# A change to a kernel

A Trainium2 kernel in raw Bass. Each change is traced through the code before it is run; then its result is given, and at the end why.

## The inputs

The reference program's inputs, by name, type and shape:

~~~text
x: float32 [16, 64, 256]
ctx_2048: float32 [16, 64, 256]
_lenS2: int32 [16]
mask_BxS2_bk0: bool [16, 64]
mask_BxS2_ik0: int32 [16, 64]
g_xattn: float32 [4]
g_ffn: float32 [4]
L0_xattn_w_q: float32 [256, 256]
L0_xattn_b_q: float32 [256]
L0_xattn_w_k: float32 [256, 256]
L0_xattn_b_k: float32 [256]
L0_xattn_w_v: float32 [256, 256]
L0_xattn_b_v: float32 [256]
L0_xattn_w_k_img: float32 [256, 256]
L0_xattn_b_k_img: float32 [256]
L0_xattn_w_v_img: float32 [256, 256]
L0_xattn_b_v_img: float32 [256]
L0_xattn_w_o: float32 [256, 256]
L0_xattn_b_o: float32 [256]
L0_xattn_g_q: float32 [256]
L0_xattn_g_k: float32 [256]
L0_xattn_g_k_img: float32 [256]
L0_ffn_A: float32 [8, 64, 256]
L0_ffn_B: float32 [8, 256, 64]
L0_ffn_Wr: float32 [8, 256]
L0_ffn_br: float32 [8]
L1_ffn_gate_w: float32 [16, 256]
L1_ffn_expert_gate_up: float32 [16, 352, 256]
L1_ffn_expert_down: float32 [16, 256, 176]
L1_ffn_shared_gate_up: float32 [1408, 256]
L1_ffn_shared_down: float32 [256, 704]
L1_ffn_shared_gate_vec: float32 [1, 256]
L2_xattn_Wq: float32 [256, 256]
L2_xattn_bq: float32 [256]
L2_xattn_Wk: float32 [256, 256]
L2_xattn_bk: float32 [256]
L2_xattn_Wv: float32 [256, 256]
L2_xattn_bv: float32 [256]
L2_xattn_Wo: float32 [256, 256]
L2_xattn_bo: float32 [256]
L2_xattn_ln_gamma: float32 [256]
L2_xattn_ln_beta: float32 [256]
L2_xattn_residual_scale: float32 []
L2_ffn_W1: float32 [1024, 256]
L2_ffn_W2: float32 [256, 1024]
L2_ffn_W3: float32 [1024, 256]
L3_xattn_Wq: float32 [256, 256]
L3_xattn_Wk: float32 [256, 256]
L3_xattn_Wv: float32 [256, 256]
L3_ffn_gate_w: float32 [32, 256]
L3_ffn_gate_bias: float32 [32]
L3_ffn_fc1_w: float32 [128, 256]
L3_ffn_fc2_w: float32 [256, 128]
L3_ffn_w1: float32 [32, 128, 128]
L3_ffn_w2: float32 [32, 128, 128]
L3_ffn_shared_up_w: float32 [512, 256]
L3_ffn_shared_down_w: float32 [256, 512]
~~~

## The kernel

This version passes the check below. Parts that the changes do not touch are left out, as marked.

~~~python
from contextlib import ExitStack, contextmanager
import numpy as np
import concourse.bass as bass
from concourse import mybir
F32 = mybir.dt.float32
BF16 = mybir.dt.bfloat16
F16 = mybir.dt.float16
F32R = mybir.dt.float32r
I32 = mybir.dt.int32
U8 = mybir.dt.uint8
ALU = mybir.AluOpType
ACT = mybir.ActivationFunctionType
AX = mybir.AxisListType
P = 128
B, S, D = 16, 64, 256
TOK = B * S
NT = TOK // P
KC = D // P
BT = P // S
HALF = 512
NL = 8
BIG = 3.0e38
NEG = -1.0e30
# ... lines 24 to 33 left out
ROWS = [("bq0", D), ("bk0", D), ("bv0", D), ("bo0", D), ("gq0", D), ("gk0", D), ("br0", E0),
        ("bv2", D), ("bo2", D), ("gamma2", D), ("beta2", D), ("bias3", E3), ("rs2", 1), ("gates", 8),
        ("first8", E0), ("lower4", G3 * G3)]
EARLY = [("wk0", KC * D), ("wq0", KC * D), ("wv0", KC * D), ("wo0", KC * D), ("ident", P), ("pair", 2), ("quad", 4)]
LATE = [("A0", KC * E0 * R0), ("B0", (E0 * R0 // P) * D), ("wr0", KC * E0), ("gate1", KC * (E1 + 1)),
# ... lines 39 to 42 left out
PIECES = -(-B * 272 // HALF) + KC * TOK // HALF
STEPS = 7
def columns(pack):
    at, out = 0, {}
    for name, n in pack:
        out[name] = (at, n)
        at += n
    return out, at
RCOL, RN = columns(ROWS)
ECOL, EN = columns(EARLY)
LCOL, LN_ = columns(LATE)
# ... lines 54 to 56 left out
class Chain:
    def __init__(self, eng, sem):
        self.eng, self.sem, self.n, self.i, self.per = eng, sem, 0, None, 0
    def value(self):
        return self.n if self.i is None else self.i * self.per + self.n
    def link(self, ins):
        ins.then_inc(self.sem, 1)
        self.n += 1
        self.eng.wait_ge(self.sem, self.value())
    @contextmanager
    def loop(self, start, end, per):
        base = self.n
        with self.eng.Fori(start, end) as i:
            self.i, self.per, self.n = i, per, base - start * per
            yield i
            assert self.n == base - start * per + per, (self.n, base, start, per)
        self.i, self.n = None, base + (end - start) * per
def flamingo_kernel(nc, x_in, ctx_in, ctxT_in, rows_in, early_in, late_in, w1_in, w2_in, w3_in,
                    mask1_in, mask2_in, identb_in, sel0_in, sel1_in, sel3_in, out):
    with ExitStack() as stack:
        def sb(name, shape, dt=F32):
            return stack.enter_context(nc.sbuf_tensor(name, shape, dt))
        def sem(name):
            return stack.enter_context(nc.semaphore(name))
        def sb_twice(name, shape):
            with nc.sbuf_tensor(name, shape, F32) as full:
                pass
            return full, sb(name + "_r", shape, F32R)
        x = sb("x", [P, NT, D])
        xn, xn_r = sb_twice("xn", [P, NT, D])
        xT = sb("xT", [P, KC, TOK])
        ctx = sb("ctx", [P, NT, D])
        ctxT = sb("ctxT", [P, KC, TOK])
        qT, qT_r = sb_twice("qT", [P, KC, TOK])
        k_tok = qT[:, :, :].rearrange("p c (t n) -> p (c t) n", n=D)
        q_tok = xn
# ... lines 93 to 95 left out
        rows = sb("rows", [P, RN])
        early = sb("early", [P, EN])
        late = sb("late", [P, LN_])
        wring = sb("wring", [P, 2, W1COLS])
        sbuf_s = sb("act_s", [P, 2, HALF])
        sbuf_t = sb("mid_t", [P, 2, HALF])
        junk, oN = sbuf_t[:, 0, :].rearrange("p (a n) -> p a n", a=2), sbuf_t[:, 1, :].rearrange("p (a n) -> p a n", a=2)
        sbuf_h, hid_r = sb_twice("hid_h", [P, 2, HALF])
        oT = sbuf_h[:, 1, :].rearrange("p (a n) -> p a n", a=2)
        gT = sb("gT", [3 * E3, TOK], BF16)
        identb = sb("identb", [P, P], BF16)
        sel0 = sb("sel0", [3 * E0, E0 * R0], BF16)
# ... lines 108 to 117 left out
        ve = sb("ve", [P, NT])
        cr = sb("cr", [P, HALF])
        ss, ssv = (cr[:, n * NT * 32:(n + 1) * NT * 32].rearrange("p (t n) -> p t n", t=NT) for n in range(2))
        ssr = sb("ssr", [P, NT, 32])
# ... lines 122 to 126 left out
        SCR = 18 * NT * E3
# ... lines 128 to 134 left out
        g3 = kpair[:, SCR + 7 * NT * E3:SCR + 9 * NT * E3].bitcast(BF16)[:, 0:NT * 3 * E3]
        cm = kpair[:, 7168:7168 + HALF].bitcast(I32)
        ps = stack.enter_context(nc.psum_tensor("ps", [P, 8, 512], F32))
        def E(name):
            a, n = ECOL[name]
            return early[:, a:a + n]
        def L(name):
            a, n = LCOL[name]
            return late[:, a:a + n]
        def R(name):
            a, n = RCOL[name]
            return rows[:, a:a + n]
        def kc(ap):
            return ap.rearrange("p (k n) -> p k n", k=KC)
        ident = E("ident")
        piece_own = kpair[:, 7168 + HALF:7168 + 2 * HALF]
        w2h = kpair[:, 0:C2 * D]
        s3 = probs_r[:, :, :].rearrange("p a n -> p (a n)")
        s5 = kpair_r[:, 4096:8192]
        W_ = W1COLS
        WH, WL, HH = ({l: r[:, a:b].rearrange("p (c n) -> p c n", c=2) for l, r in ((3, s3), (5, s5))}
                      for a, b in ((0, 2 * W_), (2 * W_, 4 * W_), (4 * W_, 4 * W_ + 2 * HALF)))
        HL = hid_r
        XH = qT_r
        XL = {3: xn_r[:, :, :].rearrange("p t n -> p (t n)").rearrange("p (c n) -> p c n", c=KC),
              5: kpair_r[:, 0:KC * TOK].rearrange("p (c n) -> p c n", c=KC)}
        W7 = [probs_r[:, n, 0:2 * 512].rearrange("p (c n) -> p c n", c=2) for n in range(2)]
        H7 = [k_[:, 0:4 * HALF].rearrange("p (c n) -> p c n", c=4) for k_ in (kpair, kpair_r)]
        HH7 = kpair_r[:, 4 * HALF:8 * HALF].rearrange("p (c n) -> p c n", c=4)
        yT = qT
        Kp = kpair[:, 0:KC * B * 2 * S].rearrange("p (c b h s) -> p c b h s", c=KC, b=B, h=2)
        Kq = kpair[:, :].bitcast(F16).rearrange("p (i c b m s) -> p i c b m s", i=2, c=KC, b=B, m=4)
        k16 = probs[:, 1, :].bitcast(F16).rearrange("p (i c n) -> p i c n", i=2, c=KC)
        q16 = qT[:, :, :].rearrange("p c n -> p (c n)").bitcast(F16).rearrange("p (i c n) -> p i c n", i=2, c=KC)
        Vp = vpair[:, 0:B * 272].rearrange("p (b j h e) -> p b j h e", b=B, j=8, h=2)
        Vq = vpair[:, 0:B * 288].rearrange("p (b j h e) -> p b j h e", b=B, j=16, h=2)
        def tok(t):
            return slice(t * P, (t + 1) * P)
        s_x, s_ctxT, s_early, s_rows, s_late, s_misc, s_out = map(sem, (
            "x_landed", "ctxT_landed", "early_landed", "rows_landed", "late_landed", "misc_landed", "out_stored"))
        s_dve, s_pool = sem("dve_chain"), sem("pool_chain")
        s_cst = sem("consts_ready")
        s_tanh = sem("tanh_ready")
        ln_var, ln_rstd, ln_xn, ln_Tfull, ln_xT = map(sem, (
            "ln_variance", "ln_rstd", "ln_normed", "ln_transposed", "ln_xT"))
        w2_bf, w2_mm, w2_ev = sem("w2_butterfly"), sem("w2_hadamard"), sem("w2_ready")
        class Named(dict):
            def __init__(self, prefix):
                super().__init__()
                self.prefix = prefix
            def __missing__(self, name):
                self[name] = sem(self.prefix + name)
                return self[name]
        A = {l: Named(f"attention{l}_") for l in (0, 4, 6)}
        a2 = Named("attention2_")
        Fs = {l: Named(f"ffn{l}_") for l in (1, 3, 5, 7, 8)}
        s_lat, s_latE = sem("lat_full"), sem("lat_ready")
        s_vq = sem("vq_cleared")
        s_piece = sem("piece_step")
        s_sel3 = sem("sel3_landed")
        block = stack.enter_context(nc.Block())
        FF = {1: 8, 3: 2 * C1, 5: 2 * C2, 7: 2 * E3, 8: 2 * C3S}
        def down_weights(l, i, c):
            if l == 3:
                return wring[:, c, W2COLS:W1COLS]
            return L("w2f")[:, bass.ds(i * (2 * D) + c * D, D)]
        def mask_keys(half, multiply, done):
            bs = slice(half * 8, half * 8 + 8)
            for h in range(4):
                for i in range(2):
                    ins = multiply(Kq[:, i, :, bs, h, :],
                                   k16[:, i, :, half * HALF:(half + 1) * HALF].rearrange("p c (b s) -> p c b s", s=S),
                                   E("quad")[:, h:h + 1])
            ins.then_inc(done, 1)
        @block.sync
        def _(sp):
            sp.dma_start(early[:, :], early_in).then_inc(s_early, 16)
            sp.dma_start(ctxT[:, :, :], ctxT_in).then_inc(s_ctxT, 16)
            sp.dma_start(rows[:, :], rows_in.partition_broadcast(P)).then_inc(s_rows, 16)
            sp.dma_start(late[:, :], late_in).then_inc(s_late, 16)
            for dst, src in ((identb[:, :], identb_in), (sel0[:, :], sel0_in), (sel1[:, :], sel1_in),
                             (m8[:, :, :], mask1_in), (mraw[:, :], mask2_in),
                             (ctx[:, :, :], ctx_in)):
                sp.dma_start(dst, src).then_inc(s_misc, 16)
            for l, w, cols, chunks in ((3, w1_in, W1COLS, C1), (5, w2_in, W2COLS, C2), (7, w3_in, 2 * W3COLS, E3 // 2)):
                f = Fs[l]
                if l > 3:
                    before = Fs[l - 2]
                    sp.wait_ge(before["up_lo"], C1 if l == 5 else C2)
                    if l == 5:
                        sp.wait_ge(before["down_lo"], C1)
                        sp.dma_start(sel3, sel3_in).then_inc(s_sel3, 16)
                for c in range(2):
                    sp.dma_start(wring[:, c, 0:cols], w[c]).then_inc(f[f"land{c}"], 16)
                with sp.Fori(1, chunks // 2) as i:
                    for c in range(2):
                        if l == 7:
                            sp.wait_ge(Fs[5]["up_lo"], i * 2 + (C2 + c - 1))
                            sp.wait_ge(Fs[5]["down_lo"], i * 2 + (C2 + c - 1))
                        else:
                            sp.wait_ge(f["up_lo"], i * 2 + (c - 1))
                        if l == 3:
                            sp.wait_ge(f["down_lo"], i * 2 + (c - 1))
                        sp.dma_start(wring[:, c, 0:cols], w[bass.ds(i * 2 + c, 1)].rearrange("o p n -> (o p) n")
                                     ).then_inc(f[f"land{c}"], 16)
            for t in range(NT):
                sp.wait_ge(Fs[8]["resid"], NT + t + 1)
                sp.dma_start(out[:, t, :], x[:, t, :]).then_inc(s_out, 16)
            sp.wait_ge(s_out, 16 * NT)
        @block.gpsimd
        def _(pool):
            ch = Chain(pool, s_pool)
            pool.dma_start(x[:, :, :], x_in).then_inc(s_x, 16)
            pool.memset(mhalf[:, 0:16], -0.5).then_inc(s_cst, 1)
            ones = mhalf[:, 16:17]
            ch.link(pool.memset(mhalf[:, 16:32], 1.0))
            def block_diagonal(v, e, first):
                if first:
                    pool.memset(vpair[:, :], 0.0).then_inc(s_cst, 1)
                else:
                    ch.link(pool.memset(vpair[:, :], 0.0))
                if first:
                    pool.wait_ge(s_cst, 2)
                for h in range(2):
                    pool.memset(v[h * S:(h + 1) * S, :, :, h, e:e + 1].rearrange("p b j e -> p b (j e)"), 1.0).then_inc(
                        s_cst if first else s_vq, 1)
                    pool.wait_ge(*((s_cst, 3 + h) if first else (s_vq, 1 + h)))
            block_diagonal(Vp, 16, True)
            def rsqrt(out_ap, tmp, src, mul, eps, n, done):
                ch.link(pool.tensor_scalar(tmp, src, mul, eps, ALU.mult, ALU.add))
                pool.tensor_tensor(out_ap, tmp, mhalf[:, 0:n], ALU.pow).then_inc(done, 1)
            def ln(l):
                for t in range(NT):
                    pool.wait_ge(ln_var, NT * l + t + 1)
                    rsqrt(rstd[:, t:t + 1], ve[:, t:t + 1], mv[:, t, 1:2], 1.0, 1e-5, 1, ln_rstd)
            def rms_0(first):
                for q in range(2):
                    pool.wait_ge(A[0]["ss"], first + 4 * q + 4)
                    r = slice(4 * q, 4 * q + 4)
                    rsqrt(ssr[:, first // NT, r], ssv[:, first // NT, r], ss[:, first // NT, r], 1.0 / D, 1e-6, 4,
                          A[0]["rms"])
            def split_weights(l, chunks, first=True, others=True):
                f = Fs[l]
                def one(c, at, down):
                    pool.wait_ge(f["up_hi"], at + 1)
                    pool.tensor_tensor(WL[l][:, c, 0:W2COLS], wring[:, c, 0:W2COLS], WH[l][:, c, 0:W2COLS],
                                       ALU.subtract).then_inc(f["up_lo"], 1)
                    pool.wait_ge(f["up_lo"], at + 1)
                    pool.wait_ge(f["down_hi"], at + 1)
                    pool.tensor_tensor(WL[l][:, c, W2COLS:W1COLS], down, WH[l][:, c, W2COLS:W1COLS],
                                       ALU.subtract).then_inc(f["down_lo"], 1)
                    pool.wait_ge(f["down_lo"], at + 1)
# ... lines 287 to 293 left out
            def squares_6(buf, first):
                for t in range(NT):
                    pool.wait_ge(A[6]["raw"], first + t + 1)
                    if first + t >= 2:
                        pool.wait_ge(A[6]["sum"], first + t - 1)
                    pool.tensor_tensor(junk[:, t % 2, :], buf[:, t, :], buf[:, t, :], ALU.mult).then_inc(A[6]["sq"], 1)
# ... lines 300 to 302 left out
            for l in range(1, NL):
# ... lines 304 to 318 left out
                if l == 1:
                    pool.wait_ge(s_late, 16)
                    pool.wait_ge(A[0]["sc_full"], 4 * NT)
                    src, dst = L("w2f"), w2h
# ... lines 323 to 330 left out
                if l == 3:
                    for k in range(4):
                        pool.wait_ge(Fs[3]["x_hi"], k + 1)
                        q = slice(k * D, (k + 1) * D)
                        pool.tensor_tensor(XL[3][:, :, q], xT[:, :, q], XH[:, :, q], ALU.subtract).then_inc(
                            Fs[3]["x_lo"], 1)
# ... lines 337 to 339 left out
                    for h in range(2):
                        r = slice(h * S, (h + 1) * S)
                        for j in range(8):
                            bias = R("bv2")[r, h * (D // 2) + 16 * j:h * (D // 2) + 16 * j + 16]
# ... lines 344 to 353 left out
            def split_7(c, at, i, low):
                pool.wait_ge(f7[f"land{c}"], i * 16 + 16)
                for n, (read, written) in enumerate((("up", "up_lo"), ("down", "down_lo"))):
                    w = slice(n * 2 * P, (n + 1) * 2 * P)
                    if low >= 2:
                        pool.wait_ge(f7[read], at * 4 - 4)
                    ch.link(pool.tensor_tensor(W7[0][:, c, w], wring[:, c, w], ones.to_broadcast([P, 2 * P]), ALU.mult))
                    pool.tensor_tensor(W7[1][:, c, w], wring[:, c, w], W7[0][:, c, w], ALU.subtract).then_inc(
                        f5[written], 1)
                    pool.wait_ge(f5[written], at + (C2 + 1))
# ... lines 364 to 367 left out
                    split_7(c, i * 2 + c, i, 2)
        @block.tensor
        def _(pe):
            def mm(o, lhsT, rhs, start=True, stop=True):
                return pe.matmul(o, lhsT, rhs, start=start, stop=stop, skip_group_check=True)
            def rows_by_width(bank, actT, t, w):
                for k in range(KC):
                    ins = mm(ps[:, bank, 0:D], actT[:, k, tok(t)], w[:, k, :], k == 0, k == KC - 1)
                return ins
            def layernorm_T(l):
                for k in range(NT // 2):
                    pe.wait_ge(ln_xn, NT * l + 2 * k + 2)
                    for j in range(2):
                        for c in range(KC):
                            ins = pe.transpose(ps[:, k, j * D + c * P:j * D + (c + 1) * P],
                                               xn[:, 2 * k + j, c * P:(c + 1) * P], ident)
                    ins.then_inc(ln_Tfull, 1)
            def xT_ready(l, tiles):
                pe.wait_ge(ln_xT, (NT // 2) * l + (tiles + 1) // 2)
            def project(a, actT, w, first, l):
                for t in range(NT):
                    if first:
                        xT_ready(l, t + 1)
                    if t >= 4:
                        pe.wait_ge(a["raw"], first + t - 3)
                    elif first:
                        pe.wait_ge(a["v_done"], B - 3 + t)
                    rows_by_width(4 + t % 4, actT, t, kc(w)).then_inc(a["pr_full"], 1)
            def transpose_normed(a, buf, first):
                for t in range(NT):
                    pe.wait_ge(a["normed"], first + t + 1)
                    if first or t >= 4:
                        pe.wait_ge(a["T_done"], first + t - 3)
                    else:
                        pe.wait_ge(a["raw"], 2 * NT - 3 + t)
                    for c in range(KC):
                        ins = pe.transpose(ps[:, 4 + t % 4, c * P:(c + 1) * P], buf[:, t, c * P:(c + 1) * P], ident)
                    ins.then_inc(a["T_full"], 1)
            def values(a, w):
                for b in range(B):
                    if b >= 4:
                        pe.wait_ge(a["v_done"], b - 3)
                    elif a is not A[4]:
                        pe.wait_ge(a["raw"], NT - 3 + b)
                    for h in range(2):
                        for k in range(KC):
                            ins = mm(ps[h * S:(h + 1) * S, 4 + b % 4, 0:D // 2], ctxT[:, k, b * S:(b + 1) * S],
                                     kc(w)[:, k, h * (D // 2):(h + 1) * (D // 2)], k == 0, k == KC - 1)
                    ins.then_inc(a["v_full"], 1)
            def pv(a, t, bank, lhs, V, n, width):
                for j in range(n):
                    for b in range(BT):
                        ins = mm(ps[b * S:(b + 1) * S, bank, j * width:(j + 1) * width], lhs(j, b),
                                 V[:, BT * t + b, j, :, :].rearrange("p h e -> p (h e)"))
                ins.then_inc(a["pv_full"], 1)
            def out_T(a, t, bank):
                pe.wait_ge(a["o_norm"], t + 1)
                for c in range(KC):
                    ins = pe.transpose(ps[:, bank, c * P:(c + 1) * P], oN[:, t % 2, c * P:(c + 1) * P], ident)
                ins.then_inc(a["oT_full"], 1)
            def out_projection(a, t, bank, w):
                pe.wait_ge(a["oT_ready"], t + 1)
                for k in range(KC):
                    ins = mm(ps[:, bank, D:2 * D], oT[:, t % 2, k * P:(k + 1) * P], kc(w)[:, k, :], k == 0, k == KC - 1)
                ins.then_inc(a["o_proj"], 1)
            a = A[0]
            pe.wait_ge(s_early, 16)
            pe.wait_ge(s_ctxT, 16)
            project(a, ctxT, E("wk0"), 0, 0)
            values(a, E("wv0"))
            layernorm_T(0)
            project(a, xT, E("wq0"), NT, 0)
            transpose_normed(a, k_tok, 0)
            transpose_normed(a, q_tok, NT)
            pe.wait_ge(a["T_done"], 2 * NT)
            for s in range(NT + 3):
                t = s
                if t < NT:
                    for j in range(4):
                        if t >= 1:
                            pe.wait_ge(a["sc_free"], 4 * (t - 1) + j + 1)
                        g = slice(32 * j, 32 * j + 32)
                        for c in range(KC):
                            for b in range(BT):
                                ins = mm(ps[b * S:(b + 1) * S, j, c * P:(c + 1) * P],
                                         qT[g, c, t * P + b * S:t * P + (b + 1) * S],
                                         Kp[g, c, BT * t + b, :, :].rearrange("p h s -> p (h s)"))
                        ins.then_inc(a["sc_full"], 1)
                t = s - 3
                if 0 <= t:
                    if t >= 1:
                        pe.wait_ge(a["resid"], t)
                    out_T(a, t, 7)
                t = s - 1
                if 0 <= t < NT:
                    pe.wait_ge(a["p_ready"], 4 * t + 4)
                    Pt = probs[:, t % 2, 0:1024].rearrange("p (j n) -> p j n", j=8)
                    if t >= 1:
                        pe.wait_ge(a["pT_act"], t)
                    for n in range(8):
                        if n == 4 and t >= 1:
                            pe.wait_ge(a["pT_dve"], t)
                        ins = pe.transpose(ps[:, 4 + n // 4, (n % 4) * P:(n % 4 + 1) * P], Pt[:, n, :], ident)
# ... lines 471 to 476 left out
                if 0 <= t < NT:
# ... lines 478 to 481 left out
                    PT = probs[:, t % 2, 1024:2048].rearrange("p (j c n) -> p j c n", j=4, c=KC)
                    pv(a, t, 6, lambda n, b: PT[:, n % 4, n // 4, b * S:(b + 1) * S], Vp, 8, 34)
            def gates_T(l, e):
                f = Fs[l]
                pe.wait_ge(f["gates"], 1)
                gv = g3[:, 0:NT * 3 * e].rearrange("p (t n) -> p t n", t=NT)
                for t in range(NT):
                    ins = pe.transpose(ps[:, 7 if l == 7 else 1, :].bitcast(BF16)[0:3 * e, tok(t)], gv[:, t, :], identb[:, :])
                ins.then_inc(f["gT_full"], 1)
                pe.wait_ge(f["gT_ready"], 1)
            def logits(l, w, e):
                for t in range(NT):
                    xT_ready(l, t + 1)
                    for k in range(KC):
                        ins = mm(ps[:, 0, t * e:(t + 1) * e], xT[:, k, tok(t)], w[:, k, :], k == 0, k == KC - 1)
                ins.then_inc(Fs[l]["logits"], 1)
            def up2(o, w, half):
                for k in range(KC):
                    ins = mm(o, w[:, k, :], xT[:, k, half * HALF:(half + 1) * HALF], k == 0, k == KC - 1)
                return ins
            def down_tokens(hid, half, w, first):
                for q in range(4):
                    t = 4 * half + q
                    ins = mm(ps[:, t // 2, (t % 2) * D:(t % 2 + 1) * D], hid[:, q * P:(q + 1) * P], w,
                             first and t % 2 == 0, True)
                return ins
            def at_least(sm, n, low):
                if low >= 1:
                    pe.wait_ge(sm, n)
            def run_units(units, up, down):
                groups = units // 4
                def group(base, low, last, first):
                    for k in range(4):
                        if not (last and k == 3):
                            up(base + (k + 1), low + k + 1, (k + 1) % 4)
                        down(base + k, low + k, k, first and k < 2)
                up(0, 0, 0)
                group(0, 0, groups == 1, True)
# ... lines 520 to 524 left out
            f = Fs[1]
            pe.wait_ge(s_late, 16)
            pe.wait_ge(s_misc, 16 * 6)
            layernorm_T(1)
            logits(1, kc(L("wr0")), E0)
# ... lines 530 to 532 left out
            def up_1(n, low, k):
                c, half = n // 2, n % 2
                at_least(f["act"], n - 1, low - 1)
                up2(ps[:, 4 + 2 * (n % 2), :], a0[:, :, c * P:(c + 1) * P], half).then_inc(f["up"], 1)
                at_least(f["h"], n - 1, low - 1)
                mm(ps[:, 5 + 2 * (n % 2), :], sel0[:, c * P:(c + 1) * P], gT[0:3 * E0, half * HALF:(half + 1) * HALF]
                   ).then_inc(f["cw"], 1)
            def down_1(n, low, k, first):
                pe.wait_ge(f["h"], n + 1)
                down_tokens(sbuf_h[:, n % 2, :], n % 2, b0[:, n // 2, :], first).then_inc(f["down"], 1)
# ... lines 543 to 548 left out
            for t in range(NT):
                xT_ready(2, t + 1)
                for b in range(BT):
                    for k in range(KC):
                        q = slice(t * P + b * S, t * P + (b + 1) * S)
                        ins = mm(ps[b * S:(b + 1) * S, 4 + t // 4, (t % 4) * S:(t % 4 + 1) * S], xT[:, k, q],
                                 ctxT[:, k, q], k == 0, k == KC - 1)
                if t % 4 == 3:
                    ins.then_inc(a2["sc_full"], 1)
# ... lines 558 to 575 left out
            def projection_T(w, actT, n0):
                for half in range(2):
                    for c in range(KC):
                        for k in range(KC):
                            ins = mm(ps[:, 4 + 2 * half + c, :], w[:, k, c * P:(c + 1) * P],
                                     actT[:, k, half * HALF:(half + 1) * HALF], k == 0, k == KC - 1)
                        ins.then_inc(a["kq_full"], 1)
# ... lines 583 to 590 left out
            def chunk_of(n, k):
                return n // 2 if isinstance(n, int) else n // 2
            def gate_up(l, o, c, g, half):
                w = [W[l][:, c, 0:W2COLS].rearrange("p (k g n) -> p k g n", k=KC, g=2)[:, :, g, :] for W in (WH, WL)]
                for n, (wi, xs) in enumerate(((w[1], XH), (w[0], XL[l]), (w[0], XH))):
                    for k in range(KC):
                        ins = mm(o, wi[:, k, :], xs[:, k, half * HALF:(half + 1) * HALF], n == 0 and k == 0,
                                 n == 2 and k == KC - 1)
                return ins
            def down_T(l, n, k, first):
                f, c, half = Fs[l], k // 2, k % 2
                pe.wait_ge(f["h_lo"], n + 1)
                if half == 0:
                    pe.wait_ge(f["down_lo"], chunk_of(n, k) + 1)
                for d in range(KC):
                    w = [W[l][:, c, W2COLS + d * P:W2COLS + (d + 1) * P] for W in (WH, WL)]
                    for m, (wi, hs) in enumerate(((w[1], HH[l]), (w[0], HL), (w[0], HH[l]))):
                        ins = mm(ps[:, 2 * half + d, :], wi, hs[:, half, :], first and m == 0, m == 2)
                ins.then_inc(f["down"], 1)
            def back_to_tokens(l):
                for t in range(NT):
                    if t % 4 == 0:
                        pe.wait_ge(Fs[l]["yT"], 2 * (t // 4) + 2)
                    for d in range(KC):
                        ins = pe.transpose(ps[:, t // 2, (t % 2) * D + d * P:(t % 2) * D + (d + 1) * P],
                                           yT[:, d, tok(t)], ident)
                    if t % 2:
                        ins.then_inc(Fs[l]["y"], 1)
# ... lines 619 to 633 left out
            def down_3(n, low, k, first):
                down_T(3, n, k, first)
# ... lines 636 to 642 left out
            for s in range(NT + 2):
# ... lines 644 to 665 left out
                if 0 <= t < NT:
# ... lines 667 to 671 left out
                    PT = probs[:, t % 2, 0:1024].rearrange("p (j c n) -> p j c n", j=4, c=KC)
# ... lines 673 to 679 left out
            def up_5(n, low, k):
                c, half = k // 2, k % 2
                if half == 0:
                    pe.wait_ge(f5["up_lo"], chunk_of(n, k) + 1)
                at_least(f5["act"], n - 1, low - 1)
                gate_up(5, ps[:, 4 + 2 * (k % 2), :], c, 0, half)
                at_least(f5["h"], n - 1, low - 1)
                gate_up(5, ps[:, 5 + 2 * (k % 2), :], c, 1, half).then_inc(f5["up"], 1)
            def down_5(n, low, k, first):
                down_T(5, n, k, first)
# ... lines 690 to 700 left out
            for s in range(NT + 1):
# ... lines 702 to 704 left out
                if t < NT:
                    for j in range(4):
                        if t >= 1:
                            pe.wait_ge(a["p_ready"], 4 * (t - 1) + j + 1)
                        g = slice(32 * j, 32 * j + 32)
                        for c in range(KC):
                            for u in range(2):
# ... lines 712 to 719 left out
                if t >= 0:
# ... lines 721 to 723 left out
                    PT = probs[:, t % 2, :].rearrange("p (j c u n) -> p j c u n", j=4, c=KC, u=2)
# ... lines 725 to 730 left out
            for half in range(2):
                for k in range(KC):
                    ins = mm(ps[:, 2 + half, :], fc1[:, k, :], xT[:, k, half * HALF:(half + 1) * HALF],
                             k == 0, k == KC - 1)
                ins.then_inc(s_lat, 1)
            u3 = L("up3").rearrange("p (c k n) -> p c k n", c=C3S, k=KC)
            d3 = L("down3").rearrange("p (c n) -> p c n", c=C3S)
            def up_8(n):
                if n >= 4:
                    pe.wait_ge(f8["act"], n - 3)
                up2(ps[:, 4 + n % 4, :], u3[:, n // 2, :, :], n % 2).then_inc(f8["up"], 1)
# ... lines 742 to 754 left out
            def up_7(n, low, k):
# ... lines 756 to 759 left out
                for m, (w, xs) in enumerate(((1, 0), (0, 1), (0, 0))):
                    ins = mm(ps[:, 4 + k % 4, :], W7[w][:, c, e * P:(e + 1) * P],
                             qT_r[:, xs, half * HALF:(half + 1) * HALF], m == 0, m == 2)
                ins.then_inc(f7["up"], 1)
                at_least(f7["h"], n - 1, low - 1)
                if isinstance(n, int):
                    chunk = sel3[:, (n // 2) * P:(n // 2 + 1) * P]
                else:
                    chunk = sel3[:, bass.ds((n - k) * (P // 2) + (k // 2) * P, P)]
                mm(ps[:, 2 + k % 2, :], chunk, gT[0:3 * E3, half * HALF:(half + 1) * HALF]).then_inc(f7["cw"], 1)
            def down_7(n, low, k, first):
                c, e, half = k // 4, k // 2 % 2, k % 2
                if k % 4 == 0:
                    pe.wait_ge(f5["down_lo"], n // 4 + (C2 + 1) if isinstance(n, int) else (n - k) // 4 + (C2 + c + 1))
                pe.wait_ge(f5["h_lo"], n + (FF[5] + 1))
                for m, (w, hs) in enumerate(((1, HH7), (0, H7[1]), (0, HH7))):
                    ins = mm(ps[:, half, :], W7[w][:, c, (2 + e) * P:(3 + e) * P], hs[:, k % 4, :], first and m == 0, m == 2)
                ins.then_inc(f7["down"], 1)
            def group_7(base, low, last, first):
                for k in range(8):
                    if not (last and k >= 5):
                        up_7(base + (k + 3), low + k + 3, (k + 3) % 8)
                    down_7(base + k, low + k, k, first and k < 2)
            for n in range(3):
                up_7(n, n, n)
# ... lines 785 to 794 left out
        def _(act):
            def copy(o, i):
                return nc.scalar.activation(o, i, ACT.Copy)
            def layernorm_evac(l):
                for k in range(NT // 2):
                    act.wait_ge(ln_Tfull, (NT // 2) * l + k + 1)
                    copy(xT[:, :, 2 * k * P:2 * (k + 1) * P].rearrange("p c (t n) -> p t c n", t=2),
                         ps[:, k, :].rearrange("p (t c n) -> p t c n", t=2, c=KC)).then_inc(ln_xT, 1)
            def keys_masked(K, t, heads, mask, src):
                for h in range(heads):
                    ins = nc.scalar.activation(K[:, :, BT * t:BT * t + BT, h, :], src, ACT.Copy,
                                               scale=mask[:, h:h + 1])
                return ins
            def squares(a, buf, first):
                for t in range(NT):
                    act.wait_ge(a["raw"], first + t + 1)
                    if first + t >= 2:
                        act.wait_ge(a["ss"], first + t - 1)
                    nc.scalar.activation(junk[:, t % 2, :], buf[:, t, :], ACT.Square,
                                         accum_out=ss[:, first // NT, t:t + 1]).then_inc(a["ss"], 1)
            def by_tokens(a, buf, first):
                for t in range(NT):
                    act.wait_ge(a["pr_full"], first + t + 1)
                    copy(buf[:, t, :], ps[:, 4 + t % 4, 0:D]).then_inc(a["raw"], 1)
                for q in range(2):
                    act.wait_ge(a["ss"], first // 4 + q + 1)
                    nc.scalar.activation(ssr[:, 4 * q:4 * q + 4, :], ssv[:, 4 * q:4 * q + 4, :], ACT.Sqrt
                                         ).then_inc(a["rms"], 1)
            def keys_out(a):
                for t in range(NT):
                    act.wait_ge(a["T_full"], t + 1)
                    keys_masked(Kp, t, 2, E("pair"), ps[:, 4 + t % 4, 0:D].rearrange("p (c b s) -> p c b s", c=KC, b=BT)
                                ).then_inc(a["T_done"], 1)
            def queries_out(a):
                for t in range(NT):
                    act.wait_ge(a["T_full"], NT + t + 1)
                    copy(qT[:, :, tok(t)], ps[:, 4 + t % 4, 0:D].rearrange("p (c n) -> p c n", c=KC)
                         ).then_inc(a["T_done"], 1)
            def out_T_evac(a, t, bank):
                act.wait_ge(a["oT_full"], t + 1)
                copy(oT[:, t % 2, :], ps[:, bank, 0:D]).then_inc(a["oT_ready"], 1)
            a = A[0]
            act.wait_ge(s_rows, 16)
            nc.scalar.activation(tg[:, :], R("gates"), ACT.Tanh).then_inc(s_tanh, 1)
            act.wait_ge(s_early, 16)
            squares(a, k_tok, 0)
            layernorm_evac(0)
            squares(a, q_tok, NT)
            keys_out(a)
            queries_out(a)
            for s in range(NT + 3):
                t = s
                if t < NT:
                    for j in range(4):
                        act.wait_ge(a["sc_free"], 4 * t + j + 1)
                        v = probs[:, t % 2, j * D:(j + 1) * D]
                        nc.scalar.activation(v, v, ACT.Exp, scale=0.25).then_inc(a["p_ready"], 1)
                t = s - 1
                if 0 <= t < NT:
                    act.wait_ge(a["pT_full"], 2 * t + 1)
                    if t >= 2:
                        act.wait_ge(a["pv_full"], t - 1)
                    copy(probs[:, t % 2, 1024:1536], ps[:, 4, :]).then_inc(a["pT_act"], 1)
                t = s - 3
                if t >= 0:
                    out_T_evac(a, t, 7)
            def gates_evac(l, e):
                f = Fs[l]
                act.wait_ge(f["gT_full"], 1)
                copy(gT[0:3 * e, :], ps[:, 7 if l == 7 else 1, :].bitcast(BF16)[0:3 * e, :]).then_inc(f["gT_ready"], 1)
            def run_units(units, one):
                for k in range(4):
                    one(k, k, k)
                with act.Fori(1, units // 4) as i:
                    for k in range(4):
                        one(i * 4 + k, 4 + k, k)
            def unit(f, func, bank, o_free):
                def one(n, low, k):
                    act.wait_ge(f["up"], n + 1)
                    if low >= 2:
                        act.wait_ge(f[o_free], n - 1)
                    nc.scalar.activation(sbuf_s[:, k % 2, :], ps[:, bank(k), :], func).then_inc(f["act"], 1)
                return one
            def up_hi(l, c, slot):
                act.wait_ge(Fs[l][f"land{slot}"], (c - slot) * 8 + 16)
                copy(WH[l][:, slot, 0:W2COLS], wring[:, slot, 0:W2COLS]).then_inc(Fs[l]["up_hi"], 1)
            def down_hi(l, i, slot):
                copy(WH[l][:, slot, W2COLS:W1COLS], down_weights(l, i, slot)).then_inc(Fs[l]["down_hi"], 1)
            def run_split_units(l, units, bank):
                f = Fs[l]
                def group(i, first, last):
                    for k in range(4):
                        n = i * 4 + k
                        act.wait_ge(f["up"], n + 1)
                        if not (first and k < 2):
                            act.wait_ge(f["h"], n - 1)
                        nc.scalar.activation(sbuf_s[:, k % 2, :], ps[:, bank(k), :], ACT.Silu).then_inc(f["act"], 1)
                        if k == 0 and not first:
                            up_hi(l, i * 2 + 1, 1)
                        if k == 2 and not last:
                            up_hi(l, i * 2 + 2, 0)
                        if k == 1 and not first:
                            act.wait_ge(f["down"], n - 1)
                            down_hi(l, i, 1)
                        if k == 3 and not last:
                            act.wait_ge(f["down"], n - 1)
                            down_hi(l, i + 1, 0)
# ... lines 902 to 907 left out
                for half in range(2):
                    act.wait_ge(f["down"], units - 1 + half)
                    for d in range(KC):
                        copy(yT[:, d, half * HALF:(half + 1) * HALF], ps[:, 2 * half + d, :]).then_inc(f["yT"], 1)
            f = Fs[1]
            layernorm_evac(1)
# ... lines 914 to 921 left out
            for half in range(2):
                act.wait_ge(a2["shift"], half + 1)
                for b in range(BT):
                    r, ts = slice(b * S, (b + 1) * S), slice(4 * half, 4 * half + 4)
                    nc.scalar.activation(pd[r, ts, b * S:(b + 1) * S], sv[r, ts, :], ACT.Exp,
                                         scale=D ** -0.5).then_inc(a2["p_ready"], 1)
# ... lines 928 to 939 left out
            for k in range(4):
                q = slice(k * D, (k + 1) * D)
                copy(XH[:, :, q], xT[:, :, q]).then_inc(f["x_hi"], 1)
            for c in range(2):
# ... lines 944 to 946 left out
            def projection_out(n0, bias, dst):
                for g in range(4):
                    half, c = g // 2, g % 2
                    act.wait_ge(a["kq_full"], n0 + g + 1)
                    nc.scalar.activation(dst[:, c, half * HALF:(half + 1) * HALF], ps[:, 4 + g, :], ACT.Identity,
                                         bias=bias[:, c:c + 1]).then_inc(a["kq_done"], 1)
            act.wait_ge(f["x_lo"], 4)
            projection_out(0, L("bqk2")[:, KC:2 * KC], xT)
            for b in range(B):
                act.wait_ge(a["v_full"], b + 1)
                for h in range(2):
                    r = slice(h * S, (h + 1) * S)
                    ins = copy(Vp[r, b, :, h, 0:16], ps[r, 4 + b % 4, 0:D // 2].rearrange("p (j e) -> p j e", e=16))
                ins.then_inc(a["v_done"], 1)
# ... lines 961 to 968 left out
            for g in range(4):
                c, half = g // 2, g % 2
                for h in range(2):
                    nc.scalar.activation(Kp[:, c, half * 8:half * 8 + 8, h, :],
                                         xT[:, c, half * HALF:(half + 1) * HALF].rearrange("p (b s) -> p b s", s=S),
                                         ACT.Copy, scale=E("pair")[:, h:h + 1]).then_inc(a["k_ready"], 1)
            act.wait_ge(a["k_ready"], 8)
# ... lines 976 to 1018 left out
            for half in range(2):
                act.wait_ge(s_lat, half + 1)
                copy(qT_r[:, 0, half * HALF:(half + 1) * HALF], ps[:, 2 + half, :]).then_inc(s_latE, 1)
            f8 = Fs[8]
            for n in range(FF[8]):
# ... lines 1024 to 1033 left out
            def hidden_hi_7(n, k):
                act.wait_ge(f["h"], n + 1)
                copy(HH7[:, k, :], H7[0][:, k, :]).then_inc(Fs[5]["h_hi"], 1)
# ... lines 1037 to 1054 left out
            for half in range(2):
                copy(qT[:, 1, half * HALF:(half + 1) * HALF], ps[:, half, :]).then_inc(s_latE, 1)
        @block.vector
        def _(v):
            ch = Chain(v, s_dve)
            link = ch.link
            def ln_stats(l, t):
                link(v.bn_stats(st[:, t, :], x[:, t, :]))
                v.bn_aggr(mv[:, t, :], st[:, t, :]).then_inc(ln_var, 1)
            def ln_norm(l, t):
                v.wait_ge(ln_rstd, NT * l + t + 1)
                v.tensor_scalar(xn[:, t, :], x[:, t, :], mv[:, t, 0:1], rstd[:, t:t + 1], ALU.subtract,
                                ALU.mult).then_inc(ln_xn, 1)
            def biased(a, buf, first, bias):
                for t in range(NT):
                    v.wait_ge(a["pr_full"], first + t + 1)
                    v.tensor_tensor(buf[:, t, :], ps[:, 4 + t % 4, 0:D], bias, ALU.add).then_inc(a["raw"], 1)
            def normalize_0(a, buf, first, gain):
                for t in range(NT):
                    v.wait_ge(a["rms"], first // 4 + t // 4 + 1)
                    v.scalar_tensor_tensor(out=buf[:, t, :], in0=buf[:, t, :], scalar=ssr[:, first // NT, t:t + 1],
                                           in1=gain, op0=ALU.mult, op1=ALU.mult).then_inc(a["normed"], 1)
            def sums_6(a, first):
                for q in range(2):
                    for t in range(4 * q, 4 * q + 4):
                        v.wait_ge(a["sq"], first + t + 1)
                        v.tensor_reduce(ss[:, t, :], junk[:, t % 2, :].rearrange("p (h e) -> p h e", e=8), AX.X,
                                        ALU.add).then_inc(a["sum"], 1)
                    v.wait_ge(a["sum"], first + 4 * q + 4)
                    v.tensor_scalar(ssv[:, 4 * q:4 * q + 4, :], ss[:, 4 * q:4 * q + 4, :], 1.0 / 8, 1e-6, ALU.mult,
                                    ALU.add).then_inc(a["ss"], 1)
# ... lines 1086 to 1098 left out
            def values(a, V, e, bias):
                for b in range(B):
                    v.wait_ge(a["v_full"], b + 1)
                    for h in range(2):
                        r = slice(h * S, (h + 1) * S)
                        src = ps[r, 4 + b % 4, 0:D // 2].rearrange("p (j e) -> p j e", e=e)
                        dst = V[r, b, :, h, 0:e]
                        if bias is None:
                            ins = v.tensor_copy(dst, src)
                        else:
                            ins = v.tensor_tensor(dst, src,
                                                  bias[r, h * (D // 2):(h + 1) * (D // 2)].rearrange("p (j e) -> p j e", e=e),
                                                  ALU.add)
                    ins.then_inc(a["v_done"], 1)
            def gate(l):
                return tg[:, (l // 2 if l % 2 == 0 else 4 + l // 2):][:, 0:1]
            def clean(ap, n):
                c, m = cr[:, 0:n], cm[:, 0:n]
                link(v.tensor_scalar(c, ap, 0.0, 1e4, ALU.max, ALU.min))
                v.tensor_scalar(m, ap, 0.0, 0.0, ALU.mult, ALU.not_equal)
                link(v.scalar_tensor_tensor(out=c, in0=ap, scalar=0.0, in1=c, op0=ALU.min, op1=ALU.add))
                link(v.tensor_scalar(c, c, -1e4, None, ALU.max))
                return v.copy_predicated(ap, m, c)
# ... lines 1122 to 1134 left out
            def residual(l, t, done, src, scalar):
                link(v.scalar_tensor_tensor(out=x[:, t, :], in0=src, scalar=scalar, in1=x[:, t, :], op0=ALU.mult,
                                            op1=ALU.add))
                if l + 1 < NL:
                    link(v.bn_stats(st[:, t, :], x[:, t, :]))
                    v.bn_aggr(mv[:, t, :], st[:, t, :]).then_inc(ln_var, 1)
                if done is not None:
                    v.sem_inc(done, 1)
            a = A[0]
            v.wait_ge(s_x, 16)
            for t in range(NT):
                ln_stats(0, t)
                if t >= 2:
                    ln_norm(0, t - 2)
            for t in range(NT - 2, NT):
                ln_norm(0, t)
            v.wait_ge(s_rows, 16)
            biased(a, k_tok, 0, R("bk0"))
            v.wait_ge(s_cst, 4)
# ... lines 1154 to 1186 left out
            def view(buf, e):
                return buf[:, 0:NT * e].rearrange("p (t e) -> p t e", t=NT)
            def over(small, e):
                return small.unsqueeze(2).to_broadcast([P, NT, e])
            def split(g, e, f):
                gv = g3[:, 0:NT * 3 * e].rearrange("p (t k e) -> p t k e", t=NT, k=3)
                r1, r2 = view(lc, e), view(la, e)
                link(v.tensor_copy(gv[:, :, 0, :], g))
                link(v.tensor_tensor(r1, g, gv[:, :, 0, :], ALU.subtract))
                link(v.tensor_copy(gv[:, :, 1, :], r1))
                link(v.tensor_tensor(r2, r1, gv[:, :, 1, :], ALU.subtract))
                v.tensor_copy(gv[:, :, 2, :], r2).then_inc(f["gates"], 1)
            def run_units(units, one):
                for k in range(4):
                    one(k, k, k)
                with v.Fori(1, units // 4) as i:
                    for k in range(4):
                        one(i * 4 + k, 4 + k, k)
# ... lines 1205 to 1222 left out
            def remainder(l, n, k):
                v.wait_ge(Fs[l]["h_hi"], n + 1)
                v.tensor_tensor(HL[:, k % 2, :], sbuf_h[:, k % 2, :], HH[l][:, k % 2, :], ALU.subtract).then_inc(
                    Fs[l]["h_lo"], 1)
            def ffn_residual(l, f, units):
                for t in range(NT + 1):
                    if t < NT:
                        if l in (3, 5):
                            v.wait_ge(f["y"], t // 2 + 1)
                        else:
                            v.wait_ge(f["down"], units - 1 + t // 4)
                        residual(l, t, None, ps[:, t // 2, (t % 2) * D:(t % 2 + 1) * D], gate(l))
                    if t >= 1:
                        ln_norm(l + 1, t - 1)
# ... lines 1237 to 1254 left out
            def one_1(n, low, k):
                v.wait_ge(f["act"], n + 1)
                v.wait_ge(f["cw"], n + 1)
                if low >= 2:
                    v.wait_ge(f["down"], n - 1)
                v.tensor_tensor(sbuf_h[:, k % 2, :], sbuf_s[:, k % 2, :], ps[:, 5 + 2 * (k % 2), :],
                                ALU.mult).then_inc(f["h"], 1)
            for n in range(FF[1]):
                one_1(n, n, n)
            v.wait_ge(s_misc, 16 * 6)
            link(v.tensor_copy(m32[:, :, :], m8[:, :, :]))
            link(v.tensor_reduce(vm[:, :], m32[:, :, :], AX.X, ALU.max))
# ... lines 1267 to 1291 left out
            EX = E1 + 8 - TOP1
# ... lines 1293 to 1340 left out
            def group_3(i, piece, ap):
                for k in range(4):
                    def steps(w):
                        return (piece * STEPS + (w + 1), w, ap) if ap is not None else ()
                    one_3(i * 4 + k, 4 * i + k if isinstance(i, int) else 4 + k, k, steps(2 * k),
                          steps(2 * k + 1) if k < 3 else ())
# ... lines 1347 to 1361 left out
            def clean_queries(g):
                half, c = g // 2, g % 2
                v.wait_ge(a["kq_done"], 4 + g + 1)
                if g >= 1:
                    v.wait_ge(a["q_ready"], g)
                clean(qT[:, c, half * HALF:(half + 1) * HALF], HALF).then_inc(a["q_ready"], 1)
            clean_queries(0)
            clean_queries(1)
            def x_lo_5(k):
                v.wait_ge(Fs[5]["x_hi"], k + 1)
                v.tensor_tensor(XL[5][:, :, 2 * k * P:2 * (k + 1) * P].rearrange("p c (t n) -> p t c n", t=2),
                                ps[:, k, :].rearrange("p (t c n) -> p t c n", t=2, c=KC),
                                XH[:, :, 2 * k * P:2 * (k + 1) * P].rearrange("p c (t n) -> p t c n", t=2),
                                ALU.subtract).then_inc(Fs[5]["x_lo"], 1)
# ... lines 1376 to 1417 left out
            def one_5(n, low, k):
                v.wait_ge(f5["act"], n + 1)
                if low >= 2:
                    v.wait_ge(f5["down"], n - 1)
                v.tensor_tensor(sbuf_h[:, k % 2, :], sbuf_s[:, k % 2, :], ps[:, 5 + 2 * (k % 2), :],
                                ALU.mult).then_inc(f5["h"], 1)
                remainder(5, n, k)
# ... lines 1425 to 1432 left out
            def remainders(first, dst, tiles):
                for t in tiles:
                    v.wait_ge(a["hi"], first + t + 1)
                    v.tensor_tensor(dst[:, 1, :, tok(t)], ps[:, 4 + t % 4, 0:D].rearrange("p (c n) -> p c n", c=KC),
                                    dst[:, 0, :, tok(t)], ALU.subtract).then_inc(a["T_done"], 1)
# ... lines 1438 to 1479 left out
            def by_group(buf):
                return buf[:, :].rearrange("p (g e) -> p g e", e=8)
# ... lines 1482 to 1500 left out
            def hidden_lo_7(n, k):
                v.wait_ge(Fs[5]["h_hi"], n + (FF[5] + 1))
                v.tensor_tensor(H7[1][:, k, :], H7[0][:, k, :], HH7[:, k, :], ALU.subtract).then_inc(Fs[5]["h_lo"], 1)
            def group_7(base, first):
                for k in range(4):
                    n = base + k
                    v.wait_ge(f7["sq"], n + 1)
                    v.wait_ge(f7["cw"], n + 1)
                    if not first:
                        v.wait_ge(f7["down"], n - 3)
                    v.tensor_tensor(H7[0][:, k, :], sbuf_t[:, k % 2, :], ps[:, 2 + k % 2, :], ALU.mult).then_inc(f7["h"], 1)
                    if not (first and k < 1):
                        hidden_lo_7(base + (k - 1), (k - 1) % 4)
# ... lines 1514 to 1520 left out
def kernel(**inputs):
# ... lines 1522 to 1526 left out
    def tiles(v):
        return v.reshape(NT, P, D).transpose(1, 0, 2)
    def wT(w):
        return w.T.reshape(-1, P, w.shape[0]).transpose(1, 0, 2).reshape(P, -1)
    def row(v):
        return v.reshape(1, -1)
    def even_odd(v, e):
        return np.moveaxis(v.reshape(*v.shape[:-1], D // 2 // e, 2, e), -2, -3).reshape(v.shape)
# ... lines 1535 to 1547 left out
    early = np.concatenate([early_d[n] for n, _ in EARLY], 1)
# ... lines 1549 to 1569 left out
    def chunks_up(g, u, n):
        both = np.stack([g.reshape(n, P, KC, P), u.reshape(n, P, KC, P)])
        return both.transpose(1, 4, 3, 0, 2).reshape(n, P, KC * 2 * P)
# ... lines 1573 to 1576 left out
    def selector(expert_of, e):
        one = (expert_of[None, :] == np.arange(e)[:, None])
        return np.concatenate([one] * 3).astype(ml_dtypes.bfloat16)
# ... lines 1580 to 1582 left out
    mask2 = np.tile(a["mask_BxS2_ik0"].T, (2, 1))
# ... lines 1584 to 1591 left out
    args = [nc.dram_tensor(k, v.shape, U8 if v.dtype == bool else mybir.dt.from_np(v.dtype), kind="ExternalInput").ap() for k, v in arrays.items()]
    args.append(nc.dram_tensor("out_dram", (P, NT, D), F32, kind="ExternalOutput").ap())
# ... lines 1594 to 1597 left out
~~~

## The check

Each version is built for the chip and then run in the instruction-level simulator with its race detector on. The run must end, and the outputs must be finite and agree with the reference within bounds. A version can fail by a data race, a semaphore race, a deadlock, NaN or inf, wrong values, a read of memory that it has not written, or a refusal by the build. The simulator fills memory that was never written with NaN and refuses most reads of bytes that still belong to an earlier tile. The race detector takes semaphore waits and drains, with what follows from them, as order. Queue order serves between TensorE's matmuls and transposes, except in the row-tile case below; on another engine it does not order a compute instruction's write after an earlier compute instruction's read, whatever the distance. It also counts as data races, when nothing orders them, two engines on one PSUM bank and 32-partition quadrant, reads included; two matmuls from different row tiles of one tiling mode into one bank and quadrant; and two Pool instructions in which different Q7 cores both read or both write the same 16 partitions, the cores being counted from each operand's start partition. A wait on an engine's compute instruction covers its earlier compute instructions. Most reads of SBUF or PSUM bytes last written under another tensor's name are refused, padding included.

## Change 1, to the kernel above

~~~diff
--- before.py
+++ after.py
@@ -208,8 +208,12 @@
             ins.then_inc(done, 1)
         @block.sync
         def _(sp):
-            sp.dma_start(early[:, :], early_in).then_inc(s_early, 16)
-            sp.dma_start(ctxT[:, :, :], ctxT_in).then_inc(s_ctxT, 16)
+            first = ECOL["wk0"][0] + ECOL["wk0"][1]
+            sp.dma_start(early[:, 0:first], early_in[:, 0:first]).then_inc(s_early, 16)
+            for half in range(2):
+                r = slice(half * HALF, (half + 1) * HALF)
+                sp.dma_start(ctxT[:, :, r], ctxT_in[:, :, r]).then_inc(s_ctxT, 16)
+            sp.dma_start(early[:, first:EN], early_in[:, first:EN]).then_inc(s_early, 16)
             sp.dma_start(rows[:, :], rows_in.partition_broadcast(P)).then_inc(s_rows, 16)
             sp.dma_start(late[:, :], late_in).then_inc(s_late, 16)
             for dst, src in ((identb[:, :], identb_in), (sel0[:, :], sel0_in), (sel1[:, :], sel1_in),
@@ -392,6 +396,8 @@
                         pe.wait_ge(a["raw"], first + t - 3)
                     elif first:
                         pe.wait_ge(a["v_done"], B - 3 + t)
+                    if t == 4 and l == 0:
+                        pe.wait_ge(s_ctxT, 32)
                     rows_by_width(4 + t % 4, actT, t, kc(w)).then_inc(a["pr_full"], 1)
             def transpose_normed(a, buf, first):
                 for t in range(NT):
@@ -434,6 +440,7 @@
             pe.wait_ge(s_early, 16)
             pe.wait_ge(s_ctxT, 16)
             project(a, ctxT, E("wk0"), 0, 0)
+            pe.wait_ge(s_early, 32)
             values(a, E("wv0"))
             layernorm_T(0)
             project(a, xT, E("wq0"), NT, 0)
@@ -836,7 +843,7 @@
             a = A[0]
             act.wait_ge(s_rows, 16)
             nc.scalar.activation(tg[:, :], R("gates"), ACT.Tanh).then_inc(s_tanh, 1)
-            act.wait_ge(s_early, 16)
+            act.wait_ge(s_early, 32)
             squares(a, k_tok, 0)
             layernorm_evac(0)
             squares(a, q_tok, NT)
~~~

### Trace

1. Inventory, in diff order.
   - Hunk 1 (SP): the single `early` load becomes two, columns `0:first` and `first:EN`. The single `ctxT` load becomes two halves, tokens 0:512 and 512:1024. Each of the four adds 16, on `s_early` or `s_ctxT`. The second `early` piece is issued after both halves of `ctxT`.
   - Hunk 2 (PE, `project`): when `t == 4 and l == 0`, `pe.wait_ge(s_ctxT, 32)`.
   - Hunk 3 (PE): `pe.wait_ge(s_early, 32)` between `project(a, ctxT, E("wk0"), 0, 0)` and `values`.
   - Hunk 4 (ACT): the wait on `s_early` moves from 16 to 32.

2. Ranges of hunk 1. `EARLY` begins with `("wk0", KC * D)`, with KC = 256/128 = 2 and D = 256, so `ECOL["wk0"] = (0, 512)` and `first = 512`. The rest is wq0, wv0, wo0 (1536 columns), ident 128, pair 2 and quad 4, so EN = 512 + 1536 + 134 = 2182. The pieces 0:512 and 512:2182 meet without gap or overlap. The `ctxT` halves cover 0:512 and 512:1024 of TOK = 1024 for both values of c. Every byte the old loads wrote is still written under the same tensor names. The source slices `ctxT_in[:, :, r]` and `early_in[:, 0:first]` presume the source has its destination's rank; the old DMAs paired them whole, which fits. The array definitions are in left-out lines of `kernel`.

3. DMA legality. Each destination has 128 partitions outermost and contiguous rows of 512 or 1670 fp32 elements in the last dimension. No cast, no transpose, SP queue. Nothing here would be refused by the build on the printed lines.

4. Do the PE reads fall in the piece each wait is meant to cover? `project(a, ctxT, E("wk0"), 0, 0)` reads `actT[:, k, tok(t)]`: t = 0 reads tokens 0:128, t = 3 reads 384:512, all in the first half. At t = 4 (512:640) the new wait for 32 comes first, and t = 7 (896:1024) follows it on the same engine. Weights `kc(w)` are columns 0:512, the first `early` piece. The second call, `project(a, xT, E("wq0"), NT, 0)`, also has l = 0 and meets 32 again, already reached. wq0 and wv0 lie past column 512 and are read after hunk 3's wait. `ident` is first used in `layernorm_T(0)`, after that wait also. If the waits mean what they intend, the regions agree.

5. Other readers. ACT first uses `early` through `E("pair")` in `keys_out`, after its wait for 32. `E("quad")` in `mask_keys` belongs to later layers; which engine calls it first is in left-out lines. Wait totals of 32 on both semaphores are reached by 16 + 16, so no wait is unreachable. SP waits on nothing before these loads, so no cycle forms there.

6. Now the waits for 16 that remain on PE: `pe.wait_ge(s_early, 16)` and `pe.wait_ge(s_ctxT, 16)`. Does a count of 16 identify the first DMA of each pair? SP issues, with no wait between them:
   - early[0:512], s_early += 16
   - ctxT first half, s_ctxT += 16
   - ctxT second half, s_ctxT += 16
   - early[512:2182], s_early += 16

   All four can be in flight together.

7. The Trainium skill's page "DMA: Bandwidth & Descriptors" says a DMA's 16 is made of separate +1 writes by up to 16 engines that finish independently, and that completion is not FIFO per issuing engine. It warns of this shape directly: when two DMAs in flight share one semaphore, a wait for the first one's total can pass on increments of the second before the first has landed. With 128 partitions k = 16 on each load.

8. Run it on `s_ctxT`. Suppose 15 engines have finished the first half (count 15) and one is behind. Engine 0 goes on to finish its share of the second half: count 16. `pe.wait_ge(s_ctxT, 16)` passes while one engine's 8 partitions of `ctxT[:, :, 0:512]` are not written. The first matmul, t = 0, reads all 128 partitions of tokens 0:128. The same arithmetic holds for `s_early`, where the second piece's increments can fill the count before wk0 has landed. Ring order on each single engine does not help, since the 16 engines are not ordered with each other.

9. Could some line close this? An order between the two increments would need SP to wait on `s_ctxT` or `s_early` before issuing the second DMA, or distinct semaphores. Hunk 1 has neither: `for half in range(2)` issues both back to back. Hunk 2's wait for 32 guards only the later half, and it stands on PE, not on the issuing queue. The waits for 32 are sound, being the full sum of both.

10. Is the pattern already present in printed code that passes? `s_misc` takes six DMAs, but its printed waits are `16 * 6`, the whole sum. `s_out` is awaited at `16 * NT`, the whole sum. `land0` and `land1` are separate semaphores, and each refill inside the Fori waits on `up_lo` first, which depends on the earlier landing having been consumed. So no printed wait takes a partial sum of DMAs issued together; the partial wait is new here.

11. PSUM and other neighbours. The new PE wait at t = 4 sits after the wait on `raw` and before bank 4 is rewritten; banks 4 to 7 are used as before. The added PE wait before `values` touches no memory. ACT's later start only delays `squares` and `layernorm_evac`; neither SP's early loads nor PE's arrival at 32 depends on ACT.

12. Weighing. The build should accept the slices, and the regions and totals are consistent. The fault is the pair of PE waits for 16 on `s_early` and `s_ctxT`, each of which increments of two unordered DMAs can meet. `s_early` is awaited first. The consequence, a read of `early` or `ctxT` not yet landed, is a possible data race under the same cause, but the ambiguous wait itself holds on every schedule and should be reported first. A simulator that treats DMAs of one queue as landing in order would let it through; that is the smaller chance. The forecast is a semaphore race.

Verdict before the run: it fails with a semaphore race (chance of passing: 14 in 100).

### Result

The version failed with a semaphore race.

~~~text
SemaphoreRace: PE (I-751) waits for semaphore $102 early_landed >= 16, which can be met by SP (I-52) (incremented it to 16) and also by SP (I-55) (incremented it to 32): on hardware the wait may pass after either.
~~~

## Trying a fix

Steps 6 to 9 found it: PE (I-751) is `pe.wait_ge(s_early, 16)`, while SP (I-52) and SP (I-55) are the two `early` pieces. `s_ctxT` has the same slip. Each stage needs a full sum; the semaphores are used up, so the first pieces borrow `s_out`, idle until the stores.

~~~diff
--- before.py
+++ after.py
@@ -210,8 +210,8 @@
         def _(sp):
             first = ECOL["wk0"][0] + ECOL["wk0"][1]
-            sp.dma_start(early[:, 0:first], early_in[:, 0:first]).then_inc(s_early, 16)
+            sp.dma_start(early[:, 0:first], early_in[:, 0:first]).then_inc(s_out, 16)
             for half in range(2):
                 r = slice(half * HALF, (half + 1) * HALF)
-                sp.dma_start(ctxT[:, :, r], ctxT_in[:, :, r]).then_inc(s_ctxT, 16)
+                sp.dma_start(ctxT[:, :, r], ctxT_in[:, :, r]).then_inc(s_ctxT if half else s_out, 16)
             sp.dma_start(early[:, first:EN], early_in[:, first:EN]).then_inc(s_early, 16)
             sp.dma_start(rows[:, :], rows_in.partition_broadcast(P)).then_inc(s_rows, 16)
@@ -245,5 +245,5 @@
                 sp.wait_ge(Fs[8]["resid"], NT + t + 1)
                 sp.dma_start(out[:, t, :], x[:, t, :]).then_inc(s_out, 16)
-            sp.wait_ge(s_out, 16 * NT)
+            sp.wait_ge(s_out, 16 * (NT + 2))
         @block.gpsimd
         def _(pool):
@@ -398,5 +398,5 @@
                         pe.wait_ge(a["v_done"], B - 3 + t)
                     if t == 4 and l == 0:
-                        pe.wait_ge(s_ctxT, 32)
+                        pe.wait_ge(s_ctxT, 16)
                     rows_by_width(4 + t % 4, actT, t, kc(w)).then_inc(a["pr_full"], 1)
             def transpose_normed(a, buf, first):
@@ -438,8 +438,7 @@
                 ins.then_inc(a["o_proj"], 1)
             a = A[0]
+            pe.wait_ge(s_out, 32)
+            project(a, ctxT, E("wk0"), 0, 0)
             pe.wait_ge(s_early, 16)
-            pe.wait_ge(s_ctxT, 16)
-            project(a, ctxT, E("wk0"), 0, 0)
-            pe.wait_ge(s_early, 32)
             values(a, E("wv0"))
             layernorm_T(0)
@@ -844,5 +843,5 @@
             act.wait_ge(s_rows, 16)
             nc.scalar.activation(tg[:, :], R("gates"), ACT.Tanh).then_inc(s_tanh, 1)
-            act.wait_ge(s_early, 32)
+            act.wait_ge(s_early, 16)
             squares(a, k_tok, 0)
             layernorm_evac(0)
~~~

Before any store, `s_out` receives only 16 + 16, and PE awaits 32. The stores wait for `Fs[8]["resid"]`, which follows from PE's later work, so their increments are ordered after that wait. The last SP wait becomes 16 * (8 + 2) = 160, the full sum. `s_ctxT` and `s_early` carry one DMA each. No semaphore is added. The remaining risk is a left-out use of `s_out` or a left-out reader of a first piece. Chance of passing: 90 in 100.

The patched version passed the check.

The run confirms that the patched waits clear both semaphore faults and that the stores may count on `s_out` again; the patched version was not run on a chip. The patch cures the fault and keeps the stages of the change. "the semaphores are used up" is shown by no printed line. What it gives up is a plain name: `s_out` now also counts loads, and `16 * (NT + 2)` must follow them.

## Why change 1 failed

The rule comes from the message, and the Trainium skill's page "DMA: Bandwidth & Descriptors" gives its mechanism: a wait for part of the increments of DMAs in flight together does not tell which of them has landed. In the original kernel a single DMA fed `s_early` and another fed `s_ctxT`, so 16 was the whole sum of each.

A chip can be harmed: the skill page reports stale partitions on trn2 from this sharing.

The trace in hindsight. Steps 6 to 8 decided it: two DMAs in flight on one semaphore, a wait for half the sum, and the recounted 15 + 1 = 16 example. Step 12 rightly put `s_early` first. The numbers first = 512, EN = 2182 and 1670 columns hold.

Step 11 is false in "only delays `squares` and `layernorm_evac`": `keys_out(a)` and `queries_out(a)` stand behind the same ACT wait, so they are delayed too. Step 9 is too narrow in "would need SP to wait on `s_ctxT` or `s_early` before issuing the second DMA, or distinct semaphores": an increment ordered after PE's wait, as by SP waiting on a PE instruction that follows it, is safe too. Neither touches the outcome, since hunk 1 has no such order.

The result settles the doubt in step 12 about a simulator that treats queue order as landing order, for `s_early`. The same slip on `s_ctxT` was reported by no run, and the patched version no longer has it. Steps 2 and 5 left source shapes and `mask_keys` callers to left-out lines.

To carry over. When one load is split into several DMAs on the same semaphore, check every remaining wait: with the pieces in flight together, of that semaphore's counts only the full sum shows that any given piece has landed, so a piece needed earlier can take a semaphore that the later pieces do not share, or the later pieces can be issued only after the earlier one has landed or after the wait for it has passed.
